# A change to a kernel

A Trainium2 kernel in raw Bass. Each change is traced through the code before it is run; then its result is given, and at the end why.

## The inputs

The reference program's inputs, by name, type and shape:

~~~text
x: float32 [128, 64, 128]
adj: float32 [64, 64]
L0_gnn_W1: float32 [128, 128]
L0_gnn_b1: float32 [128]
L0_gnn_W2: float32 [128, 128]
L0_gnn_b2: float32 [128]
L0_ffn_router_w: float32 [8, 128]
L0_ffn_w1: float32 [8, 341, 128]
L0_ffn_w2: float32 [8, 128, 341]
L0_ffn_w3: float32 [8, 341, 128]
L1_gnn_W1: float32 [256, 128]
L1_gnn_b1: float32 [256]
L1_gnn_g1: float32 [256]
L1_gnn_be1: float32 [256]
L1_gnn_W2: float32 [128, 256]
L1_gnn_b2: float32 [128]
L1_gnn_g2: float32 [128]
L1_gnn_be2: float32 [128]
L1_ffn_Wr: float32 [128, 8]
L1_ffn_W1s: float32 [128, 512]
L1_ffn_b1s: float32 [512]
L1_ffn_W2s: float32 [512, 128]
L1_ffn_b2s: float32 [128]
L1_ffn_W1p: float32 [8, 128, 512]
L1_ffn_b1p: float32 [8, 512]
L1_ffn_W2p: float32 [8, 512, 128]
L1_ffn_b2p: float32 [8, 128]
~~~

## The kernel

This version passes the check below. Parts that the changes do not touch are left out, as marked.

~~~python
import numpy as np
import concourse.bass as bass
from concourse import mybir
from contextlib import ExitStack
F32 = mybir.dt.float32
I32 = mybir.dt.int32
U32 = mybir.dt.uint32
ALU = mybir.AluOpType
ACT = mybir.ActivationFunctionType
AX = mybir.AxisListType
N = 64
P = 128
D = 128
STEPS = N - 2
HALF = N // 2
POINTS = (16, 28, 28)
MOST = max(POINTS)
PASSES = len(POINTS)
REFINE = 3
BIG = 1e15
ND, NP, NA = 12, 6, 5
LEVELS = 6
EARLY_SUMS = 108
SCALE_AT = 9
LATE_SUMS = 2 * N + 1 - EARLY_SUMS
C_ID = 0
C_ONE = C_ID + P
C_LOW = C_ONE + P
C_FLIP = C_LOW + N
C_PAIR = C_FLIP + N
C_GRID = C_PAIR + P
C_PT = C_GRID + POINTS[0]
C_DOWN = C_PT + MOST
C_J = C_DOWN + N
C_THR = C_J + 1
C_COLS = C_THR + N
def constants():
    c = np.zeros((P, C_COLS), np.float32)
    i = np.arange(P)
    c[:, C_ID:C_ID + P] = np.eye(P)
# ... lines 41 to 51 left out
    def __init__(self, eng, sem):
        self.eng, self.sem, self.n = eng, sem, 0
    def inc(self, ins):
        self.n += 1
        ins.then_inc(self.sem, 1)
        return self.n
    def chain(self, ins):
        self.eng.wait_ge(self.sem, self.inc(ins))
        return self.n
class Events:
    MADE = dict(
# ... lines 63 to 71 left out
    def __init__(self, S):
        self.sem = {name: S(f"eig_{engine}_event") for engine, names in self.MADE.items() for name in names}
        self.place = {name: i + 1 for names in self.MADE.values() for i, name in enumerate(names)}
    def on(self, name):
        return self.sem[name], 1
    def at(self, name):
        return self.sem[name], self.place[name]
def eig_memory(sb, wide):
    m = {}
    for name, shape in dict(
        A=[N, N], AT=[P, N], rowsum=[P, 4], dinv=[P, 4], dd=[P, N], L=[N, N], H=[N, N],
        Ah=[P, N], QT=[N, N], Q=[N, N], c=[N, 8], AI=[N, 2 * N],
        T=[N, N], QA=[N, N], B=[N, N], VR=[N, N], VRT=[N, N], hjunk=[N, N], SS=[N, N], VV=[N, N], YY=[N, N], F=[N, N],
        PA=[N, N], PAT=[N, N], PB=[N, N], PBT=[N, N], WA=[N, N], WB=[N, N], YTN=[N, N],
        TB=[P, N], EB=[P, N], NE2=[P, N], lim=[P, 8], xs=[P, MOST], RC=[P, MOST], cnt=[P, MOST], below=[N, P],
        JX=[P, MOST], SG=[P, 4 * MOST],
        TX1=[P, N], PV1=[P, N],
        PVC=[P, N], DM=[N, N], g=[N, N], g2=[N, N], onehot=[N, N], rf=[N, N], rb=[N, N], zf=[N, N], zb=[N, N],
        Z=[N, N], ZT=[N, N], sq=[N, N], zc=[N, 8],
        X=[N, N], XT=[N, N], R=[N, N], AX=[N, N], LD=[N, N], den=[N, N], num=[N, N], E0=[N, N], mask=[N, N], GR=[N, N], sq2=[N, N], den2=[N, N], inv=[N, N], NEB=[N, N], picks=[N, 2], chosen=[P, MOST],
        W=[N, N], sg=[N, 12], sc=[N, 24], UT2=[N, P],
    ).items():
        m[name] = sb("eg_" + name, shape)
    size = HALF * MOST
    m["picks"] = m["picks"].bitcast(U32)
# ... lines 97 to 102 left out
def at_step(k):
    trailing = N - 1 - k
    return trailing, trailing - 1
def tridiagonal_vector(nc, dve, S, E, C, m, ps):
    V, c, SS = nc.vector, m["c"], m["SS"]
    hd, hp, ha = S("hh_dve"), S("hh_pe"), S("hh_act")
    A = m["AI"][:, N:2 * N]
# ... lines 110 to 115 left out
        def done(n):
            dve.wait_ge(hd, k * ND + n)
# ... lines 118 to 150 left out
def tridiagonal_tensor(nc, pe, S, E, C, m, ps):
    T = nc.tensor
    hd, hp = S("hh_dve"), S("hh_pe")
    A = m["AI"][:, N:2 * N]
# ... lines 155 to 157 left out
        def from_column(out, rows, col, rhs):
            T.matmul(out, A[0:rows, col:col + 1].to_broadcast([rows, N]), rhs, start=True, stop=True).then_inc(hp, 1)
# ... lines 160 to 169 left out
def tridiagonal_scalar(nc, act, S, E, C, m, ps, t):
    F = nc.scalar
# ... lines 172 to 194 left out
def basis_tensor(nc, pe, S, E, C, m, ps):
    T = nc.tensor
# ... lines 197 to 233 left out
CHAIN = 2 + 4 * (HALF - 1)
def sect_at(p):
    return sum(CHAIN + (10 if n == 0 else 8 if n + 1 < PASSES else 6) for n in range(p))
def sections_vector(nc, dve, S, E, C, m, ps, t, rest):
    V = nc.vector
    TB, NE2, lim = m["TB"], m["NE2"], m["lim"]
    sect = S("sect_dve")
    for p, points in enumerate(POINTS):
        done = [sect_at(p)]
        TX, PV = m["TX"][p], m["PV"][p]
        xs, RC, JX, cnt = (m[n][:, 0:points] for n in ("xs", "RC", "JX", "cnt"))
        def link(ins):
            done[0] += 1
            ins.then_inc(sect, 1)
            dve.wait_ge(sect, done[0])
        places = C[:, C_PT:C_PT + points] if p else C[:, C_GRID:C_GRID + points]
        link(V.tensor_scalar(xs, places, lim[:, 4:5], lim[:, 3:4], ALU.mult, ALU.add))
        if p:
            dve.wait_ge(S("sect_sign"), p * HALF)
        link(V.tensor_tensor(TX, TB[:, 0:HALF].unsqueeze(2).to_broadcast([P, HALF, points]),
                             xs.unsqueeze(1).to_broadcast([P, HALF, points]), ALU.subtract))
        last = TX[:, 0, :]
        halves = (slice(0, points // 2), slice(points // 2, points))
        def step(ins):
            done[0] += 1
            ins.then_inc(sect, 1)
        for i in range(1, HALF):
# ... lines 261 to 269 left out
            if p == 1 and i == SCALE_AT:
                first_norm_scale(nc, dve, rest, S, E, t)
        dve.wait_ge(sect, done[0])
        link(V.reciprocal(RC[0:N, :], last[0:N, :]))
# ... lines 274 to 295 left out
def sections_scalar(nc, act, S, E, m, t):
    SG = m["SG"].rearrange("p (w q) -> p w q", w=4)
# ... lines 298 to 315 left out
def sections_tensor(nc, pe, S, E, C, m, ps):
    T = nc.tensor
    pair = C[:, C_PAIR:C_PAIR + P]
    SG = m["SG"].rearrange("p (w q) -> p w q", w=4)
# ... lines 320 to 334 left out
def eig_vector(nc, dve, S, E, C, m, ps, t, rest):
    UB, UTB, AHB = t["UB"], t["UTB"], t["AHB"]
    V = nc.vector
# ... lines 338 to 340 left out
    A, AT = m["A"], m["AT"]
# ... lines 342 to 386 left out
    SS, AI, F = m["SS"], m["AI"], m["F"]
# ... lines 388 to 417 left out
    ch(V.tensor_scalar(lim[:, 4:5], lim[:, 2:3], 2.0 / (N * POINTS[0] + 1), None, ALU.mult))
    sections_vector(nc, dve, S, E, C, m, ps, t, rest)
    TX, PV, RC = m["TX1"], m["PV1"], m["RC"]
    points = POINTS[-1]
# ... lines 422 to 425 left out
    a = own.inc(V.copy_predicated(m["PICK"], m["chosen"].unsqueeze(1).to_broadcast([P, HALF - 1, points]),
                                  m["PV"][-1][:, 1:HALF, :]))
    V.scalar_tensor_tensor(out=m["JX"][:, 0:points], in0=m["xs"][:, 0:points], scalar=1.0, in1=RC[:, 0:points], op0=ALU.mult,
                           op1=ALU.mult, accum_out=lim[:, 6:7]).then_inc(*E.on("lam_ready"))
    dve.wait_ge(own.sem, a)
# ... lines 431 to 440 left out
    DF, DM, NEB = m["PVC"][0:N, :], m["DM"], m["NEB"]
# ... lines 442 to 467 left out
    Z = m["Z"]
# ... lines 469 to 478 left out
    cuts, after = slice(15, 48, 16), slice(16, 49, 16)
# ... lines 480 to 569 left out
def eig_tensor(nc, pe, S, E, C, m, ps):
    T = nc.tensor
    ident, ones, flip = C[0:N, C_ID:C_ID + N], C[0:N, C_ONE:C_ONE + P], C[0:N, C_FLIP:C_FLIP + N]
    twice = C[0:N, C_PAIR:C_PAIR + P]
    def mm(out, lhsT, rhs):
        return T.matmul(out, lhsT, rhs, start=True, stop=True)
# ... lines 576 to 616 left out
    pe.wait_ge(*E.at(f"x_ready{REFINE}"))
    mm(ps[0][0:N, 0:N], m["X"][:, :], m["Q"][:, :]).then_inc(*E.on("w_ready"))
    pe.wait_ge(*E.at("ut_ready"))
    mm(ps[1][:, 0:N], m["UT2"][:, :], ident).then_inc(*E.on("blocks_ready"))
    mm(ps[2][:, 0:N], twice, m["UT2"][:, 0:N]).then_inc(*E.on("turned_blocks_ready"))
def eig_pool(nc, pool, S, m):
    pool.wait_ge(S("sect_dve"), sect_at(1))
    nc.gpsimd.memset(m["PICK"], 0.0).then_inc(S("sect_blank"), 1)
def eig_scalar(nc, act, S, E, C, m, ps, t):
    act.wait_ge(S("const_in"), 16)
    act.wait_ge(*E.at("deg_ready"))
    act.wait_ge(S("eig_dve"), 1)
    nc.scalar.activation(m["c"][:, 2:4], m["c"][:, 0:2], ACT.Sqrt).then_inc(*E.on("deg_root"))
    tridiagonal_scalar(nc, act, S, E, C, m, ps, t)
    basis_scalar(nc, act, S, E, m, ps)
    sections_scalar(nc, act, S, E, m, t)
    act.wait_ge(*E.at("znorm2"))
    nc.scalar.activation(m["zc"][:, 3:4], m["zc"][:, 2:3], ACT.Sqrt).then_inc(*E.on("znorm"))
    act.wait_ge(*E.at("turned_blocks_ready"))
    nc.scalar.copy(t["UTB"][0:N, 0:N], ps[2][0:N, 0:N]).then_inc(S("ut_half"), 1)
    nc.scalar.copy(t["UTB"][N:P, N:P], ps[2][N:P, 0:N]).then_inc(*E.on("ut_blocks"))
TILES = 16
PAIRS = 4
TOK = PAIRS * P
E8 = 8
HID0 = 341
CH0 = [(0, 128), (128, 128), (256, 85)]
CH1 = 4
EPS = 1e-5
GQ = 8
GROUPS = N // GQ
GT = GQ // PAIRS
TS = 256
TOKENS = TILES * TOK
NT = (2 * TOKENS + E8 * (TS - 1)) // TS
CAP = TOKENS + TS
ROW = P + 2
NOWHERE = 1 << 20
WB = (2 * HID0 + 3 * P, 2 * CH1 * P + CH1)
WST = (WB[0], WB[1] + P)
WSH = 2 * CH1 * P + CH1 + P
CHUNKS = (3, CH1)
BLOCKS = 10
SPLIT = (True, True)
PURE = -(-(TOKENS - E8 * (TS - 1)) // TS)
FIRSTS = (TOKENS + E8 * (TS - 1)) // TS
EARLY = 54
RING = 18
EACH = 8
ZERO = E8 * CAP * ROW // (P * BLOCKS)
K_TRI = 0
K_W8 = K_TRI + P
K_RESET = K_W8 + E8 * GQ
K_CARRY = K_RESET + 2 * E8 * GQ
K_BASE = K_CARRY + E8
K_IOTA = K_BASE + E8
K_J = K_IOTA + 32
K_J256 = K_J + 1
K_R2 = K_J256 + 1
K_OFF = K_R2 + 2
K_COLS = K_OFF + E8
def route_constants():
    c = np.zeros((P, K_COLS), np.float32)
    i = np.arange(P)
    c[:, K_TRI:K_TRI + P] = i[:, None] < i[None, :]
    c[:, K_W8:K_W8 + E8 * GQ] = np.repeat(E8 - np.arange(E8), GQ)
    c[:, K_RESET:K_RESET + 2 * E8 * GQ] = np.tile(np.arange(GQ) > 0, 2 * E8)
    c[0, K_CARRY:K_CARRY + E8] = CAP * np.arange(E8)
    c[:, K_BASE:K_BASE + E8] = CAP * np.arange(E8)
    c[:, K_IOTA:K_IOTA + 32] = TS * np.arange(32)
    c[:, K_J] = i
    c[:, K_J256] = TS * i
    c[:, K_R2] = 2 * i
    c[:, K_R2 + 1] = 2 * i + 1
    c[:, K_OFF:K_OFF + E8] = np.arange(E8)
    return c
SM = {}
def small_layout():
    at = 0
    for name, n in dict(w1g0=P, w2g0=P, b1g0=1, wr0=E8, wr1=E8, w1g1=2 * P, b1g1=2, w2g1=2 * P, b2g1=1, g1=2, be1=2,
                        g2=1, be2=1, b2row=TOK).items():
        SM[name] = (at, at + n)
        at += n
    return at
SMALL = small_layout()
def group(ap):
    return ap.rearrange("p (e q) -> p q e", e=E8)
def by_expert(ap):
    return ap.rearrange("p (e q) -> p e q", q=GQ)
def per_q(ap):
    return ap.unsqueeze(2).to_broadcast([P, GQ, E8])
ROUTED = dict(lg=TILES, lg_free=GROUPS, carried=GROUPS, rank=GROUPS, slots=2 * GROUPS, shift=GROUPS, gap=GROUPS, exp=2 * GROUPS,
              picked=GROUPS, gates=GROUPS, total=1, limits=1, limit_row=1, first=1)
SENT = [16 * N if split else 32 * N for split in SPLIT]
def due(s, lag):
    g, rest = divmod(s - lag, GT)
    return [g] if rest == 0 and 0 <= g < GROUPS else []
class Router:
    def __init__(self, nc, S, K, t, ps, layer):
        self.nc, self.S, self.K, self.t, self.layer = nc, S, K, t, layer
        self.split = SPLIT[layer]
        self.ways = 2 if self.split else 1
        self.lg, self.rank = ps[5][:, 0:E8 * GQ], ps[7][:, 0:self.ways * E8 * GQ]
        self.total, self.limit = ps[5][:, 256:256 + self.ways * E8], ps[5][:, 272:272 + NT]
    def s(self, name):
        return self.S(f"route_{name}")
    def past(self, name, n):
        return ROUTED[name] * self.layer + n
    def logits(self, pe, tile, xT):
        g = tile // GT
        if tile % GT == 0 and g >= 1:
            pe.wait_ge(self.s("lg_free"), self.past("lg_free", g))
        for q in range(PAIRS):
            at = (tile % GT) * PAIRS + q
            ins = self.nc.tensor.matmul(group(self.lg)[:, at, :], xT[:, q * P:(q + 1) * P],
                                        self.t[f"wr{self.layer}"], start=True, stop=True)
        ins.then_inc(self.s("lg"), 1)
# ... lines 734 to 767 left out
    def marks(self):
        r = self.t["rt"]
        return r["o"] if self.split else r["s"]
    def exp(self, act, g):
        s, c = self.s, self.t["rc"]
        if self.layer == 0:
            act.wait_ge(s("shift"), self.past("shift", g + 1))
            self.nc.scalar.activation(self.t["rt"]["x"], self.t["rt"]["x"], ACT.Exp).then_inc(s("exp"), 1)
        act.wait_ge(s("gap"), self.past("gap", g + 1))
        self.nc.scalar.activation(c["e2"], c["d"], ACT.Exp).then_inc(s("exp"), 1)
    def count(self, pe, g):
        T, r = self.nc.tensor, self.t["rt"]
        ones = self.t["ones"]
        pe.wait_ge(self.s("picked"), self.past("picked", g + 1))
        if g >= 1:
            pe.wait_ge(self.s("slots"), self.past("slots", 2 * g))
        T.matmul(self.rank, self.K[:, K_TRI:K_TRI + P], self.marks(), start=True, stop=False)
        T.matmul(self.rank, ones, r["e"][:, 0:self.ways * E8 * GQ], start=False, stop=True).then_inc(self.s("rank"), 1)
# ... lines 786 to 798 left out
    def gates(self, dve, own, g):
# ... lines 800 to 809 left out
        own.chain(V.reciprocal(c["m1"], c["mx"]))
        V.tensor_copy(self.t["pay"][:, qs, P + 1], c["m1"]).then_inc(own.sem, 1); own.n += 1
        own.chain(V.tensor_tensor(self.t["gate2"][:, qs], c["m1"], c["e2"], ALU.mult))
        V.nop().then_inc(s("gates"), 1)
    def scatter(self, pool, g, xs, ready):
        pool.wait_ge(self.s("slots"), self.past("slots", 2 * (g + 1)))
        pool.wait_ge(self.s("gates"), self.past("gates", g + 1))
        ready(g)
        for q in range(g * GQ, (g + 1) * GQ):
            self.send(q, 0, xs).then_inc(self.s("sent"), 16)
    def mark_second(self, pool):
        self.all_sent(pool)
        self.nc.gpsimd.iota(self.t["payi"][:, :, P], pattern=[[1, N]], base=TOKENS, channel_multiplier=N
                            ).then_inc(self.s("marked"), 1)
        self.nc.gpsimd.tensor_copy(self.t["pay"][:, :, P + 1], self.t["gate2"]).then_inc(self.s("marked"), 1)
        pool.wait_ge(self.s("marked"), 2 * (self.layer + 1))
    def send(self, q, k, xs):
        return self.nc.gpsimd.indirect_dma_start(
            out=xs, out_offset=bass.IndirectOffsetOnAxis(ap=self.t["slot"][:, k, q:q + 1], axis=0),
            in_=self.t["pay"][:, q, :], in_offset=None, bounds_check=E8 * CAP - 1, oob_is_err=False)
    def all_sent(self, eng):
        eng.wait_ge(self.s("sent"), sum(SENT[:self.layer + 1]))
    def table(self, dve, own):
        V, K, c, S, s = self.nc.vector, self.K, self.t["rc"], self.S, self.s
# ... lines 834 to 838 left out
        def by_part(ap):
            return ap.rearrange("p (k e) -> p k e", e=E8)
        def each_part(ap):
            return ap.unsqueeze(1).to_broadcast([P, parts, E8])
# ... lines 843 to 883 left out
    def real_rows(self, dve, own):
        V, K, s = self.nc.vector, self.K, self.s
        dve.wait_ge(s("limit_row"), self.past("limit_row", 1))
        for h in range(2):
            own.chain(V.tensor_scalar(self.t["real"][:, :, h], self.limit, K[:, K_R2 + h:K_R2 + h + 1],
                                      None, ALU.is_gt))
    def second_slots(self, own, ahead, base, step, look):
        V, second = self.nc.vector, self.t["second"]
        look = look.rearrange("p (q e) -> p q e", e=E8)
        own.inc(V.tensor_copy(step[:, 0:1], ahead[:, 0:1]))
        own.inc(V.tensor_tensor(step[:, 1:E8], ahead[:, 1:E8], ahead[:, 0:E8 - 1], ALU.subtract))
        own.chain(V.tensor_tensor(look, second.unsqueeze(2).to_broadcast([P, N, E8]),
                                  base.unsqueeze(1).to_broadcast([P, N, E8]), ALU.is_ge))
        own.chain(V.tensor_tensor(look, look, step.unsqueeze(1).to_broadcast([P, N, E8]), ALU.mult))
        own.chain(V.tensor_reduce(self.t["after"], look, AX.X, ALU.add))
        V.tensor_tensor(self.t["slot"][:, 1, :], second, self.t["after"], ALU.add).then_inc(self.s("second"), 1)
    def sum_counts(self, pe):
        s = self.s
        pe.wait_ge(s("carried"), self.past("carried", GROUPS))
        self.nc.tensor.matmul(self.total, self.t["ones"], self.t["carry"][:, GROUPS, :], start=True,
                              stop=True).then_inc(s("total"), 1)
    def spread_limits(self, pe):
        s = self.s
        pe.wait_ge(s("limits"), self.past("limits", 1))
        self.nc.tensor.matmul(self.limit, self.t["ones"], self.t["tb"]["diag"][:, 0:NT], start=True,
                              stop=True).then_inc(s("limit_row"), 1)
def pairs(ap):
    return ap.rearrange("p (q d) -> p q d", q=PAIRS)
def norm_sums(V, dve, own, t, x, eps_sem):
    for q in range(PAIRS):
        n = own.inc(V.bn_stats(t["bn"][:, q, :], x[:, q, :]))
    dve.wait_ge(own.sem, n)
    for q in range(PAIRS):
        n = own.inc(V.bn_aggr(t["mv"][:, q, :], t["bn"][:, q, :]))
    dve.wait_ge(own.sem, n)
    V.tensor_scalar(t["sd"][:, 0, :], t["mv"][:, :, 1], EPS, None, ALU.add).then_inc(eps_sem, 1)
# ... lines 920 to 938 left out
def first_norm_root(nc, act, S, E, t):
    A, l = nc.scalar, t["l1"]
    act.wait_ge(S("l1_sq"), N)
    A.activation(l["var"], l["sq"], ACT.Copy, scale=1.0 / D, bias=EPS).then_inc(*E.on("l1_var"))
    act.wait_ge(*E.at("l1_var"))
    A.activation(l["root"], l["var"], ACT.Sqrt).then_inc(*E.on("l1_root"))
def first_norm_scale(nc, dve, own, S, E, t):
    V, l = nc.vector, t["l1"]
    dve.wait_ge(*E.at("l1_root"))
    own.chain(V.reciprocal(l["inv"], l["root"]))
    V.tensor_tensor(l["off"], l["nm"], l["inv"], ALU.mult).then_inc(*E.on("l1_scale"))
def first_norm_apply(nc, act, S, E, t, q):
    l = t["l1"]
    if q == 0:
        act.wait_ge(*E.at("l1_scale"))
    nc.scalar.activation(t["mixed"][:, q, 0:P], t["X"][:, q, :], ACT.Identity, bias=l["off"][:, q:q + 1],
                         scale=l["inv"][:, q:q + 1]).then_inc(S("l1_done"), 1)
A0_STEPS = TILES + 5
def gnn0_pe(nc, pe, S, E, t, ps, route):
    T = nc.tensor
    for s in range(A0_STEPS):
        if s < TILES:
# ... lines 961 to 968 left out
            for q in range(PAIRS):
                ins = T.matmul(ps[0][:, q * P:(q + 1) * P], t["mixed"][:, s * PAIRS + q, 0:P], t["UB"], start=True, stop=True)
            ins.then_inc(S("a0_agg"), 1)
        for g in due(s, GT + 4):
            route.count(pe, g)
# ... lines 974 to 981 left out
        if 3 <= s < TILES + 3:
# ... lines 983 to 985 left out
            for q in range(PAIRS):
                ins = T.transpose(ps[4][:, q * P:(q + 1) * P], t["pay"][:, (s - 3) * PAIRS + q, 0:P], t["ident"])
            ins.then_inc(S("a0_t"), 1)
        if s < TILES:
# ... lines 990 to 1001 left out
def gnn0_act(nc, act, S, t, ps, route):
    A = nc.scalar
    act.wait_ge(S("small_in"), 16)
    for s in range(A0_STEPS):
# ... lines 1006 to 1008 left out
        if s < TILES:
            act.wait_ge(S("a0_agg"), s + 1)
            if s >= 2:
                act.wait_ge(S("a0_h"), s - 1)
# ... lines 1013 to 1023 left out
        if s < TILES:
            act.wait_ge(S("a0_h"), s + 1)
            if s >= 2:
                act.wait_ge(S("a0_o"), s - 1)
            A.activation(t["gh"][s % 2], ps[1][:, :], ACT.Relu, bias=t["b1g0"]).then_inc(S("a0_gh"), 1)
        for g in due(s, GT + 3):
            route.exp(act, g)
def gnn0_dve(nc, dve, own, S, t, ps, route):
    V, X = nc.vector, t["X"]
    dve.wait_ge(S("a0_rows"), 1)
    V.tensor_copy(t["rows"], ps[6][:, 0:1]).then_inc(S("a0_rows_out"), 1)
    dve.wait_ge(S("cleared"), 16 * BLOCKS)
    for s in range(A0_STEPS):
        if 2 <= s < TILES + 2:
            T = s - 2
            dve.wait_ge(S("a0_root"), T + 1)
            own.chain(V.reciprocal(t["sd"][:, 2, :], t["sd"][:, 1, :]))
            for q in range(PAIRS):
                ins = V.tensor_scalar(t["pay"][:, T * PAIRS + q, 0:P], X[:, T * PAIRS + q, :], t["mv"][:, q, 0:1],
                                      t["sd"][:, 2, q:q + 1], ALU.subtract, ALU.mult)
            ins.then_inc(S("a0_xh2"), 1)
        for g in due(s, GT + 3):
            route.choose(dve, own, g)
        for g in due(s, GT + 4):
            route.place(dve, own, g)
            route.gates(dve, own, g)
        if 1 <= s <= TILES:
            T = s - 1
            xt = X[:, T * PAIRS:(T + 1) * PAIRS, :]
            dve.wait_ge(S("a0_out"), s)
            dve.wait_ge(S("a0_pre"), s)
            if T >= 1:
                dve.wait_ge(S("a0_xh2"), T)
            V.tensor_tensor(xt, xt, pairs(ps[3][:, :]), ALU.add).then_inc(S("a0_xadd"), 1)
            dve.wait_ge(S("a0_xadd"), T + 1)
            norm_sums(V, dve, own, t, xt, S("a0_var"))
def clear_rows(nc, pool, S, zeros, xs):
    nc.gpsimd.memset(zeros, 0.0).then_inc(S("zeros"), 1)
    pool.wait_ge(S("zeros"), 1)
    pool.wait_ge(S("x_in"), 32)
    blocks = xs.rearrange("r c -> (r c)").rearrange("(n p x) -> n p x", p=P, x=ZERO)
    for n in range(BLOCKS):
        pool.dma_start(blocks[n], zeros).then_inc(S("cleared"), 16)
    pool.wait_ge(S("cleared"), 16 * BLOCKS)
def mark_first(nc, pool, S, t, layer):
    nc.gpsimd.iota(t["payi"][:, :, P], pattern=[[1, N]], base=0, channel_multiplier=N).then_inc(S("ids"), 1)
    pool.wait_ge(S("ids"), layer + 1)
def gnn0_pool(nc, pool, S, t, route, xs):
    mark_first(nc, pool, S, t, 0)
    pool.wait_ge(S("a0_rows_out"), 1)
    pool.wait_ge(S("small_in"), 16)
    nc.gpsimd.tensor_scalar(t["b2mixed"], t["b2row"], t["rows"], None, ALU.mult).then_inc(S("a0_b2"), 1)
    pool.wait_ge(S("a0_b2"), 1)
    pool.wait_ge(S("l1_done"), N)
    for T in range(TILES):
        xt = t["X"][:, T * PAIRS:(T + 1) * PAIRS, :]
        nc.gpsimd.tensor_tensor(xt, xt, pairs(t["b2mixed"]), ALU.add).then_inc(S("a0_pre"), 1)
    def ready(g):
        pool.wait_ge(S("a0_xh2"), GT * (g + 1))
    for g in range(GROUPS):
        route.scatter(pool, g, xs, ready)
def uses(slot, ways):
    return len(range(slot, NT, ways))
FIRST_LAYER = dict(w=NT, t=NT, xt=NT, goal=NT, ys=NT, freed=NT - 3, up=3 * NT, hs=3 * NT, hh=3 * NT,
                   down=NT)
FIRST_LAYER.update({f"xin{i}": 16 * uses(i, 4) for i in range(4)})
FIRST_LAYER.update({f"back{i}": 32 * uses(i, 3) for i in range(3)})
def experts_sp(nc, sp, S, t, route, xs, planes):
    layer = route.layer
    s = lambda n: S(f"tile_{n}")
    past = lambda name, n: FIRST_LAYER[name] * layer + n
    route.all_sent(sp)
    sp.wait_ge(S("route_first"), layer + 1)
    for j in range(NT):
        if route.split and j == PURE:
            sp.wait_ge(S("route_sent_second"), 16 * N * sum(SPLIT[:layer + 1]))
        at = sp.value_load(t["first"][j:j + 1, 0:1], min_val=0, max_val=E8 * CAP - TS)
        if j >= 4:
            sp.wait_ge(s("t"), past("t", j - 3))
            sp.wait_ge(s("goal"), past("goal", j - 3))
            sp.wait_ge(s("ys"), past("ys", j - 3))
        sp.dma_start(t["xin"][j % 4], xs[bass.ds(at, TS), :].rearrange("(p h) c -> p (h c)", h=2)
                     ).then_inc(s(f"xin{j % 4}"), 16)
        if EARLY <= j < EARLY + TILES:
            fetch_early(sp, S, t, planes, layer, j - EARLY)
def experts_pool(nc, pool, S, t, route, xs, planes):
    layer = route.layer
    s = lambda n: S(f"tile_{n}")
    past = lambda name, n: FIRST_LAYER[name] * layer + n
    def give_back(j):
        pool.wait_ge(s("goal"), past("goal", j + 1))
        if j >= 3:
            pool.wait_ge(s(f"back{j % 3}"), past(f"back{j % 3}", 32 * (j // 3)))
            pool.nop().then_inc(s("freed"), 1)
        pool.wait_ge(s("ys"), past("ys", j + 1))
        for h in range(2):
            nc.gpsimd.indirect_dma_start(
                out=planes, out_offset=bass.IndirectOffsetOnAxis(ap=t["goal"][:, j * 2 + h:j * 2 + h + 1], axis=0),
                in_=t["ysb"][j % RING][:, h, :], in_offset=None, bounds_check=2 * TOKENS - 1, oob_is_err=False,
            ).then_inc(s(f"back{j % 3}"), 16)
    j = 0
    if route.split:
        pool.wait_ge(S("route_second"), sum(SPLIT[:layer + 1]))
        route.mark_second(pool)
        for q in range(N):
            route.send(q, 1, xs).then_inc(S("route_sent_second"), 16)
            if q % EACH == EACH - 1:
                give_back(j)
                j += 1
    for j in range(j, NT):
        give_back(j)
def experts_dve(nc, dve, own, S, t, ps, route):
# ... lines 1136 to 1138 left out
    V, W = nc.vector, t["W"]
    def weights(j):
        expert = dve.value_load(t["expert"][j:j + 1, 0:1], min_val=0, max_val=E8 - 1)
        if j >= 2:
            dve.wait_ge(s("down"), past("down", j - 1))
        if layer == 1:
            if j >= 2:
                dve.wait_ge(s("biased"), j - 1)
            V.tensor_copy(t["wst"][j % 2][:, WB[1]:WST[1]], t["b2p"][:, bass.ds(expert * P, P)]).then_inc(s("b2"), 1)
        V.tensor_copy(t["wst"][j % 2][:, 0:WB[layer]], W[:, bass.ds(expert * WB[layer], WB[layer])]).then_inc(s("w"), 1)
    def turned(j):
        dve.wait_ge(s(f"xin{j % 4}"), past(f"xin{j % 4}", 16 * (j // 4 + 1)))
        V.copy_predicated(t["goal"][:, 2 * j:2 * j + 2], t["real"][:, j, :],
                          t["xini"][j % 4].rearrange("p (h c) -> p h c", h=2)[:, :, P]).then_inc(s("goal"), 1)
        dve.wait_ge(s("t"), past("t", j + 1))
        if j >= 2:
            dve.wait_ge(s("down"), past("down", j - 1))
        V.tensor_copy(t["xte"][j % 2], ps[6][:, 0:TS]).then_inc(s("xt"), 1)
# ... lines 1157 to 1198 left out
def experts_act(nc, act, S, t, ps, layer):
    s = lambda n: S(f"tile_{n}")
    past = lambda name, n: FIRST_LAYER[name] * layer + n
    A = nc.scalar
    n_c = CHUNKS[layer]
    for j in range(NT):
        for c in range(n_c):
            n = n_c * j + c
            act.wait_ge(s("up"), past("up", n + 1))
            if layer == 0:
                w = CH0[c][1]
                if j >= 1:
                    act.wait_ge(s("hh"), past("hh", n - 2))
                A.activation(t["hs"][c][0:w, :], ps[c][0:w, 0:TS], ACT.Silu).then_inc(s("hs"), 1)
            else:
                if j >= 1:
                    act.wait_ge(s("down"), past("down", j))
                A.activation(t["hh"][c], ps[c][:, 0:TS], ACT.Gelu,
                             bias=t["wst"][j % 2][:, 2 * CH1 * P + c:2 * CH1 * P + c + 1]).then_inc(s("hh"), 1)
def experts_pe(nc, pe, S, t, ps, layer):
    s = lambda n: S(f"tile_{n}")
    past = lambda name, n: FIRST_LAYER[name] * layer + n
    T = nc.tensor
    n_c = CHUNKS[layer]
    def turn_in(j):
        pe.wait_ge(s(f"xin{j % 4}"), past(f"xin{j % 4}", 16 * (j // 4 + 1)))
        if j >= 1:
            pe.wait_ge(s("xt"), past("xt", j))
        for h in range(2):
            ins = T.transpose(ps[6][:, h * P:(h + 1) * P], t["xin"][j % 4][:, h * ROW:h * ROW + P], t["ident"])
        ins.then_inc(s("t"), 1)
    def up(j, c):
# ... lines 1231 to 1242 left out
    def down(j, c):
        n = CH0[c][1] if layer == 0 else P
        at = 2 * HID0 if layer == 0 else CH1 * P
        pe.wait_ge(s("hh"), past("hh", n_c * j + c + 1))
        if c == 0 and j >= 2:
            pe.wait_ge(s("ys"), past("ys", j - 1))
        for h in range(2):
            ins = T.matmul(ps[4 + j % 2][:, h * P:(h + 1) * P], t["hh"][c][0:n, h * P:(h + 1) * P],
                           t["wst"][j % 2][0:n, at + c * P:at + (c + 1) * P], start=(c == 0 and h == 0),
                           stop=(c == n_c - 1 and h == 1))
        if c == n_c - 1:
            ins.then_inc(s("down"), 1)
# ... lines 1255 to 1265 left out
def plane(planes, k, T):
    return planes.rearrange("(k p q) c -> k p q c", k=2, p=P)[k][:, T * PAIRS:(T + 1) * PAIRS, :]
def fetch_early(sp, S, t, planes, layer, T):
    if T == 0:
        sp.wait_ge(S("tile_freed"), FIRST_LAYER["freed"] * layer + FIRSTS)
    if T >= 4:
        sp.wait_ge(S("early_add"), TILES * layer + T - 3)
    sp.dma_start(t["yb"][T], plane(planes, 0, T)).then_inc(S(f"early{T % 4}"), 16)
def fetch_second(sp, S, t, planes, layer):
    sp.wait_ge(S("early_add"), TILES * (layer + 1))
    for w in range(3):
        sp.wait_ge(S(f"tile_back{w}"), 32 * uses(w, 3) * (layer + 1))
    for T in range(TILES):
        if T >= 8:
            sp.wait_ge(S("late_add"), TILES * layer + T - 7)
        sp.dma_start(t["yb"][T], plane(planes, 1, T)).then_inc(S(f"late{T % 8}"), 16)
def add_plane(V, dve, S, t, layer, T, name, lanes):
    xt = t["X"][:, T * PAIRS:(T + 1) * PAIRS, :]
    dve.wait_ge(S(f"{name}{T % lanes}"), 16 * (TILES // lanes * layer + T // lanes + 1))
    V.tensor_tensor(xt, xt, t["yb"][T], ALU.add).then_inc(S(f"{name}_add"), 1)
MIX_STEPS = TILES + 4
def mix_dve(nc, dve, own, S, t):
    V = nc.vector
    for s in range(MIX_STEPS):
# ... lines 1290 to 1292 left out
        if s >= 4:
            T = s - 4
# ... lines 1295 to 1306 left out
def mix_act(nc, act, S, t, ps):
    A = nc.scalar
    for s in range(MIX_STEPS):
# ... lines 1310 to 1312 left out
        if 2 <= s <= TILES + 1:
            T = s - 2
# ... lines 1315 to 1318 left out
        if 1 <= s <= TILES:
            T = s - 1
# ... lines 1321 to 1328 left out
        if 3 <= s <= TILES + 2:
            T = s - 3
# ... lines 1331 to 1334 left out
def mix_pe(nc, pe, S, t, ps):
    T = nc.tensor
# ... lines 1337 to 1352 left out
def batch_norm_dve(nc, dve, own, S, t, n, chunks, stats, gamma, beta, out):
    V = nc.vector
    dve.wait_ge(S(f"bn{n}_stats"), chunks * TILES)
    for c in range(chunks):
        own.chain(V.bn_aggr(t["bmv"][:, c, :], stats[:, c, :]))
    V.tensor_scalar(t["bsd"][:, 0:chunks], t["bmv"][:, 0:chunks, 1], EPS, None, ALU.add).then_inc(S(f"bn{n}_var"), 1)
    dve.wait_ge(S(f"bn{n}_root"), 1)
    own.chain(V.reciprocal(t["bsd"][:, 4:4 + chunks], t["bsd"][:, 2:2 + chunks]))
    own.chain(V.tensor_tensor(out[:, 0, :], t["bsd"][:, 4:4 + chunks], gamma, ALU.mult))
    own.chain(V.tensor_tensor(t["bsd"][:, 6:6 + chunks], t["bmv"][:, 0:chunks, 0], out[:, 0, :], ALU.mult))
    V.tensor_tensor(out[:, 1, :], beta, t["bsd"][:, 6:6 + chunks], ALU.subtract).then_inc(S(f"bn{n}_ready"), 1)
def batch_norm_act(nc, act, S, t, n, chunks):
    act.wait_ge(S(f"bn{n}_var"), 1)
    nc.scalar.activation(t["bsd"][:, 2:2 + chunks], t["bsd"][:, 0:chunks], ACT.Sqrt).then_inc(S(f"bn{n}_root"), 1)
def out_act(nc, act, S, t):
    act.wait_ge(S("bn1_ready"), 1)
    for T in range(TILES):
        if T >= 3:
            act.wait_ge(S("o_mm"), T - 2)
        for c in range(2):
            ins = nc.scalar.activation(t["hid"][T % 3][:, c, :], t["HP"][:, c, T * TOK:(T + 1) * TOK], ACT.Relu,
                                       bias=t["bn1"][:, 1, c:c + 1], scale=t["bn1"][:, 0, c:c + 1])
        ins.then_inc(S("o_hid"), 1)
def out_pe(nc, pe, S, t, ps):
    for T in range(TILES):
        pe.wait_ge(S("o_hid"), T + 1)
        if T >= 3:
            pe.wait_ge(S("o_out"), T - 2)
        for c in range(2):
            ins = nc.tensor.matmul(ps[T % 3][:, :], t["w2g1"][:, c * P:(c + 1) * P], t["hid"][T % 3][:, c, :],
                                   start=(c == 0), stop=(c == 1))
        ins.then_inc(S("o_mm"), 1)
def out_dve(nc, dve, S, t, ps):
    V = nc.vector
    for T in range(TILES):
        tk = slice(T * TOK, (T + 1) * TOK)
        dve.wait_ge(S("o_mm"), T + 1)
        V.tensor_scalar(t["OUT1"][:, tk], ps[T % 3][:, :], t["b2g1"], None, ALU.add).then_inc(S("o_out"), 1)
        dve.wait_ge(S("o_out"), T + 1)
        V.bn_stats(t["bno"][:, 0, T * 6:(T + 1) * 6], t["OUT1"][:, tk]).then_inc(S("bn2_stats"), 1)
A1_STEPS = TILES + 7
LAG = 6
RATE = 6
UNITS = 2 * CH1 * TILES
A1_STEPS = 3 + -(-UNITS // RATE)
PLACED = TILES + 3
def units(s):
    return range(max(0, RATE * (s - 3)), min(UNITS, max(0, RATE * (s - 2))))
def unit(n):
    i, k = divmod(n, 2 * CH1)
    return i, k, k in (0, 1, 3, 5), (0, 1, 0, 2, 1, 3, 2, 3)[k]
def gnn1_pe(nc, pe, S, t, ps, route):
    T = nc.tensor
    def up(i, c):
        n = CH1 * i + c
        if c == 0:
            pe.wait_ge(S("a1_xT"), i + 1)
        if n >= 2:
            pe.wait_ge(S("a1_hh"), n - 1)
        T.matmul(ps[2 + c % 2][:, :], t["WS"][:, c * P:(c + 1) * P], t["x1"][i], start=True,
                 stop=True).then_inc(S("a1_up"), 1)
    def down(i, c):
        pe.wait_ge(S("a1_hh"), CH1 * i + c + 1)
        if c == 0 and i >= 2:
            pe.wait_ge(S("a1_xsh"), i - 1)
        for q in range(PAIRS):
            ins = T.matmul(ps[4 + 2 * (i % 2)][:, q * P:(q + 1) * P], t["sh"][c][:, q * P:(q + 1) * P],
                           t["WS"][:, (CH1 + c) * P:(CH1 + c + 1) * P], start=(c == 0 and q == 0),
                           stop=(c == CH1 - 1 and q == PAIRS - 1))
        if c == CH1 - 1:
            ins.then_inc(S("a1_down"), 1)
    def shared(n):
        i, k, rising, c = unit(n)
        if rising:
            up(i, c)
        else:
            down(i, c)
    pe.wait_ge(S("w1_in"), 32)
    for s in range(A1_STEPS):
# ... lines 1432 to 1447 left out
        if 2 <= s < TILES + 2:
# ... lines 1449 to 1452 left out
            for q in range(PAIRS):
                ins = T.transpose(ps[1][:, q * P:(q + 1) * P], t["pay"][:, i * PAIRS + q, 0:P], t["ident"])
            ins.then_inc(S("a1_t2"), 1)
        for n in todo[2:4]:
# ... lines 1457 to 1462 left out
def gnn1_act(nc, act, S, t, ps, route):
    A = nc.scalar
    def gelu(n):
        i, k, rising, c = unit(n)
        if not rising:
            return
        n = CH1 * i + c
        act.wait_ge(S("a1_up"), n + 1)
        if i >= 1:
            act.wait_ge(S("a1_down"), i)
        A.activation(t["sh"][c], ps[2 + c % 2][:, :], ACT.Gelu,
                     bias=t["WS"][:, 2 * CH1 * P + c:2 * CH1 * P + c + 1]).then_inc(S("a1_hh"), 1)
# ... lines 1475 to 1491 left out
def gnn1_dve(nc, dve, own, S, t, ps, route):
    V, X = nc.vector, t["X"]
    def affine(T):
        if T >= 2:
            dve.wait_ge(S("a1_t1"), T - 1)
        V.tensor_scalar(t["mgm"][T % 2], t["OUT1"][:, T * TOK:(T + 1) * TOK], t["bn2"][:, 0, 0:1], t["bn2"][:, 1, 0:1],
                        ALU.mult, ALU.add).then_inc(S("a1_gm"), 1)
    def add_shared(i):
        xt = X[:, i * PAIRS:(i + 1) * PAIRS, :]
        dve.wait_ge(S("a1_xh"), i + 1)
        dve.wait_ge(S("a1_down"), i + 1)
        V.tensor_tensor(xt, xt, pairs(ps[4 + 2 * (i % 2)][:, :]), ALU.add).then_inc(S("a1_xsh"), 1)
    dve.wait_ge(S("bn2_ready"), 1)
    affine(0)
    for s in range(A1_STEPS):
        if s + 1 < TILES:
            affine(s + 1)
        if 1 <= s <= TILES:
            T = s - 1
            dve.wait_ge(S("a1_root"), s)
            own.chain(V.reciprocal(t["sd"][:, 2, :], t["sd"][:, 1, :]))
            for q in range(PAIRS):
                ins = V.tensor_scalar(t["pay"][:, T * PAIRS + q, 0:P], X[:, T * PAIRS + q, :], t["mv"][:, q, 0:1],
                                      t["sd"][:, 2, q:q + 1], ALU.subtract, ALU.mult)
            ins.then_inc(S("a1_xh"), 1)
# ... lines 1517 to 1544 left out
    for n in units(A1_STEPS - 1):
        i, k, rising, c = unit(n)
        if k == 2 * CH1 - 1:
            add_shared(i)
def gnn1_pool(nc, pool, S, t, route, xs):
    pool.wait_ge(S("bn2_ready"), 1)
    mark_first(nc, pool, S, t, 1)
    def ready(g):
        pool.wait_ge(S("a1_xh"), GT * (g + 1))
    for g in range(GROUPS):
        route.scatter(pool, g, xs, ready)
def last_dve(nc, dve, S, t):
    V = nc.vector
    for T in range(TILES):
        dve.wait_ge(S("early_add"), TILES + T + 1)
        add_plane(V, dve, S, t, 1, T, "late", 8)
def last_store(pool, S, t, out):
    for T in range(TILES):
        qs = slice(T * PAIRS, (T + 1) * PAIRS)
        pool.wait_ge(S("late_add"), TILES + T + 1)
        pool.dma_start(out[:, qs, :], t["X"][:, qs, :]).then_inc(S("stored"), 16)
    pool.wait_ge(S("stored"), 16 * TILES)
def build(nc, d, out, scratch):
    with ExitStack() as ctx:
        def sb(name, shape):
            return ctx.enter_context(nc.sbuf_tensor(name, shape, F32))
        sems = {}
        def S(name):
            if name not in sems:
                sems[name] = ctx.enter_context(nc.semaphore(name))
            return sems[name]
        xs, planes = scratch
        ps = [ctx.enter_context(nc.psum_tensor(f"bank{i}", [P, 512], F32)) for i in range(8)]
        C = sb("consts", [P, C_COLS])
        K = sb("kroute", [P, K_COLS])
        small = sb("small", [P, SMALL])
        X = sb("X", [P, N, D])
        U1 = sb("u1", [P, TOKENS])
        PAY = sb("pay", [P, 2 * N * ROW])
        W = sb("wreg", [P, E8 * WB[1] + WSH])
        assert E8 * WB[0] <= E8 * WB[1] + WSH
        work = sb("work", [P, 10 * TOK])
        t = dict(X=X, W=W, ident=C[:, C_ID:C_ID + P], ones=C[:, C_ONE:C_ONE + P])
        for name, (a, b) in SM.items():
            t[name] = small[:, a:b]
        for name in ("UB", "UTB", "AHB"):
            t[name] = sb(name, [P, P])[:, :]
        t["pay"], t["mixed"] = [PAY[:, k * N * ROW:(k + 1) * N * ROW].rearrange("p (q r) -> p q r", r=ROW) for k in range(2)]
        t["payi"] = PAY[:, :].bitcast(I32)[:, 0:N * ROW].rearrange("p (q r) -> p q r", r=ROW)
        t["HP"] = PAY[:, 0:2 * TOKENS].rearrange("p (c t) -> p c t", c=2)
        t["OUT1"] = U1[:, :]
        t["yb"] = [pairs(U1[:, T * TOK:(T + 1) * TOK]) for T in range(TILES)]
        t["WS"] = W[:, E8 * WB[1]:E8 * WB[1] + WSH]
        r = sb("rt", [P, 11 * E8 * GQ])
        t["rt"] = {n: r[:, k * E8 * GQ:(k + 1) * E8 * GQ] for k, n in enumerate(("a", "b", "x", "s", "lg", "o1", "o2"))}
        t["rt"].update({n: r[:, k * E8 * GQ:(k + 2) * E8 * GQ] for n, k in (("o", 5), ("i", 7), ("e", 9))})
        r = sb("rc", [P, 6 * GQ])
        t["rc"] = {n: r[:, k * GQ:(k + 1) * GQ] for k, n in enumerate(("m1", "m2", "mx", "d", "e2", "z"))}
        ways = [2 if split else 1 for split in SPLIT]
        carry = sb("carry", [P, sum(ways) * (GROUPS + 1) * E8])
        slot = ctx.enter_context(nc.sbuf_tensor("slot", [P, 2, 2, N], I32))
        ints = ctx.enter_context(nc.sbuf_tensor("ints", [P, 2, 2], I32))
        goal = ctx.enter_context(nc.sbuf_tensor("goal", [P, 2, 2 * NT], I32))
        real = ctx.enter_context(nc.sbuf_tensor("real", [P, 2, 2 * NT], U32))
        r = sb("tb", [P, 8 * 3 * E8 + P + 1])
        t["tb"] = {n: r[:, k * 3 * E8:(k + 1) * 3 * E8] for k, n in enumerate(("n", "k", "end", "start", "u", "m", "e", "f"))}
        t["tb"]["diag"] = r[:, 24 * E8:24 * E8 + P]
        t["tb"]["v"] = r[:, 24 * E8 + P:24 * E8 + P + 1]
        t["bn"], t["mv"], t["sd"] = sb("bn", [P, PAIRS, 6]), sb("mv", [P, PAIRS, 2]), sb("sd", [P, 3, PAIRS])
        nm = sb("norm", [P, 2, 2, PAIRS])
        t["norm"] = [nm[:, w, :, :] for w in range(2)]
        t["bnh"], t["bno"] = sb("bnh", [P, 2, TILES * 6]), sb("bno", [P, 1, TILES * 6])
        t["bmv"], t["bsd"], t["bn1"], t["bn2"] = sb("bmv", [P, 2, 2]), sb("bsd", [P, 8]), sb("bn1", [P, 2, 2]), sb("bn2", [P, 2, 1])
        at = [0]
        def room(region, n):
            at[0] += n
            return region[:, at[0] - n:at[0]]
        def take(n):
            return room(work, n)
        at[0] = N * ROW
        t["wst"] = [room(PAY, WST[1]) for _ in range(2)]
        xin = [room(PAY, 2 * ROW) for _ in range(4)]
        t["xin"], t["xini"] = xin, [a.bitcast(I32) for a in xin]
        for name, n in dict(xte=2, hh=4, hs=3).items():
            t[name] = [room(PAY, TS) for _ in range(n)]
        t["ysb"] = [work[:, k * TS:(k + 1) * TS].rearrange("p (h c) -> p h c", h=2) for k in range(RING)]
        t["yt"] = [room(PAY, TS).rearrange("p (h c) -> p h c", h=2) for _ in range(2)]
        t["b2p"] = room(PAY, E8 * P)
        at[0] = 0
        t["mxh"] = [pairs(take(TOK)) for _ in range(2)]
# ... lines 1635 to 1650 left out
        def piece(name, shape):
            w = shape[1]
            spot[0] += w
            return U1[0:shape[0], spot[0] - w:spot[0]]
        m = eig_memory(piece, work)
        assert spot[0] <= 13 * TOK, spot
        def layer_view(layer):
            v = dict(t)
            lo, w = sum(ways[:layer]), ways[layer]
            v["carry"] = carry[:, lo * (GROUPS + 1) * E8:(lo + w) * (GROUPS + 1) * E8].rearrange("p (g e) -> p g e", e=w * E8)
            v["slot"] = slot[:, layer, :, :]
            v["first"], v["expert"] = ints[:, layer, 0:1], ints[:, layer, 1:2]
            v["goal"] = goal[:, layer, :]
            v["real"] = real[:, layer, :].rearrange("p (j h) -> p j h", h=2)
            return v
        views = [layer_view(0), layer_view(1)]
        routes = [Router(nc, S, K, views[k], ps, k) for k in range(2)]
        E = Events(S)
        block = ctx.enter_context(nc.Block())
        @block.sync
        def _(sp):
            sp.dma_start(C[:, :], d["consts"]).then_inc(S("const_in"), 16)
            sp.dma_start(m["A"], d["adj"]).then_inc(S("adj_in"), 16)
            sp.dma_start(m["AT"][0:N, :], d["adjT"]).then_inc(S("adj_in"), 16)
            sp.dma_start(m["AT"][N:P, :], d["adjT"]).then_inc(S("adj_in"), 16)
            for h in range(2):
                sp.dma_start(X[h * N:(h + 1) * N, :, :],
                             d["x"].rearrange("(p two) n d -> two n p d", two=2)[h]).then_inc(S("x_in"), 16)
            sp.dma_start(small[:, :], d["small"]).then_inc(S("small_in"), 16)
            sp.dma_start(K[:, :], d["kroute"]).then_inc(S("kroute_in"), 16)
            sp.dma_start(W[:, 0:E8 * WB[0]], d["w0"]).then_inc(S("w0_in"), 16)
            experts_sp(nc, sp, S, views[0], routes[0], xs, planes[0])
            fetch_second(sp, S, t, planes[0], 0)
            sp.wait_ge(S("tile_w"), NT)
            sp.dma_start(W[:, 0:E8 * WB[1]], d["w1"]).then_inc(S("w1_in"), 16)
            sp.dma_start(t["WS"], d["ws"]).then_inc(S("w1_in"), 16)
            sp.wait_ge(S("o_hid"), TILES)
            sp.dma_start(t["b2p"], d["b2p"]).then_inc(S("b2p_in"), 16)
            experts_sp(nc, sp, S, views[1], routes[1], xs, planes[1])
            fetch_second(sp, S, t, planes[1], 1)
        @block.tensor
        def _(pe):
            eig_tensor(nc, pe, S, E, C, m, ps)
            pe.wait_ge(S("kroute_in"), 16)
            gnn0_pe(nc, pe, S, E, t, ps, routes[0])
            routes[0].sum_counts(pe)
            routes[0].spread_limits(pe)
            experts_pe(nc, pe, S, views[0], ps, 0)
            mix_pe(nc, pe, S, t, ps)
            out_pe(nc, pe, S, t, ps)
            gnn1_pe(nc, pe, S, t, ps, routes[1])
            experts_pe(nc, pe, S, views[1], ps, 1)
        @block.vector
        def _(dve):
            own = Count(dve, S("dve_own"))
            eig_vector(nc, dve, S, E, C, m, ps, t, own)
            dve.wait_ge(S("small_in"), 16)
            dve.wait_ge(S("kroute_in"), 16)
            for layer in range(2):
                w = 2 if SPLIT[layer] else 1
                own.chain(nc.vector.tensor_copy(views[layer]["carry"][:, 0, :].rearrange("p (k e) -> p k e", e=E8),
                                                K[:, K_CARRY:K_CARRY + E8].unsqueeze(1).to_broadcast([P, w, E8])))
            gnn0_dve(nc, dve, own, S, t, ps, routes[0])
            routes[0].table(dve, own)
            routes[0].real_rows(dve, own)
            experts_dve(nc, dve, own, S, views[0], ps, routes[0])
            mix_dve(nc, dve, own, S, t)
            batch_norm_dve(nc, dve, own, S, t, 1, 2, t["bnh"], t["g1"], t["be1"], t["bn1"])
            out_dve(nc, dve, S, t, ps)
            batch_norm_dve(nc, dve, own, S, t, 2, 1, t["bno"], t["g2"], t["be2"], t["bn2"])
            gnn1_dve(nc, dve, own, S, t, ps, routes[1])
            experts_dve(nc, dve, own, S, views[1], ps, routes[1])
            last_dve(nc, dve, S, t)
        @block.scalar
        def _(act):
            eig_scalar(nc, act, S, E, C, m, ps, t)
            gnn0_act(nc, act, S, t, ps, routes[0])
            experts_act(nc, act, S, views[0], ps, 0)
            mix_act(nc, act, S, t, ps)
            batch_norm_act(nc, act, S, t, 1, 2)
            out_act(nc, act, S, t)
            batch_norm_act(nc, act, S, t, 2, 1)
            gnn1_act(nc, act, S, t, ps, routes[1])
            experts_act(nc, act, S, views[1], ps, 1)
        @block.gpsimd
        def _(pool):
            clear_rows(nc, pool, S, PAY[:, 0:ZERO], xs)
            eig_pool(nc, pool, S, m)
            gnn0_pool(nc, pool, S, t, routes[0], xs)
            experts_pool(nc, pool, S, views[0], routes[0], xs, planes[0])
            pool.wait_ge(S("early_add"), TILES)
            for T in range(TILES):
                add_plane(nc.gpsimd, pool, S, t, 0, T, "late", 8)
            gnn1_pool(nc, pool, S, t, routes[1], xs)
            experts_pool(nc, pool, S, views[1], routes[1], xs, planes[1])
            last_store(pool, S, t, out)
def kernel(x, adj, L0_gnn_W1, L0_gnn_b1, L0_gnn_W2, L0_gnn_b2, L0_ffn_router_w, L0_ffn_w1, L0_ffn_w2, L0_ffn_w3,
           L1_gnn_W1, L1_gnn_b1, L1_gnn_g1, L1_gnn_be1, L1_gnn_W2, L1_gnn_b2, L1_gnn_g2, L1_gnn_be2,
           L1_ffn_Wr, L1_ffn_W1s, L1_ffn_b1s, L1_ffn_W2s, L1_ffn_b2s, L1_ffn_W1p, L1_ffn_b1p, L1_ffn_W2p, L1_ffn_b2p):
    import concourse.bacc as bacc
    from concourse.bass_utils import run_bass_kernel_spmd
    A = np.asarray
    def column(a, n=1):
        return A(a).reshape(n, P).T
    def rows(a):
        a = A(a)
        return a.reshape(-1, P, a.shape[-1]).transpose(1, 0, 2).reshape(P, -1)
    small = dict(
        w1g0=A(L0_gnn_W1), w2g0=A(L0_gnn_W2), b1g0=column(L0_gnn_b1), wr0=A(L0_ffn_router_w).T, wr1=A(L1_ffn_Wr),
        w1g1=A(L1_gnn_W1).T, b1g1=column(L1_gnn_b1, 2), w2g1=rows(A(L1_gnn_W2).T), b2g1=column(L1_gnn_b2),
        g1=column(L1_gnn_g1, 2), be1=column(L1_gnn_be1, 2), g2=column(L1_gnn_g2), be2=column(L1_gnn_be2),
        b2row=np.tile(A(L0_gnn_b2).reshape(1, P), (P, PAIRS)),
    )
    w0 = np.zeros((P, E8, WB[0]), np.float32)
    w0[:, :, 0:HID0] = A(L0_ffn_w1).transpose(2, 0, 1)
    w0[:, :, HID0:2 * HID0] = A(L0_ffn_w3).transpose(2, 0, 1)
    for c, (a, w) in enumerate(CH0):
        w0[0:w, :, 2 * HID0 + c * P:2 * HID0 + (c + 1) * P] = A(L0_ffn_w2)[:, :, a:a + w].transpose(2, 0, 1)
    w1 = np.zeros((P, E8, WB[1]), np.float32)
    w1[:, :, 0:CH1 * P] = A(L1_ffn_W1p).transpose(1, 0, 2)
    w1[:, :, CH1 * P:2 * CH1 * P] = A(L1_ffn_W2p).reshape(E8, CH1, P, P).transpose(2, 0, 1, 3).reshape(P, E8, CH1 * P)
    w1[:, :, 2 * CH1 * P:2 * CH1 * P + CH1] = A(L1_ffn_b1p).reshape(E8, CH1, P).transpose(2, 0, 1)
    ws = np.concatenate([A(L1_ffn_W1s), rows(L1_ffn_W2s), column(L1_ffn_b1s, CH1),
# ... lines 1774 to 1781 left out
    d = {k[3:]: nc.dram_tensor(k, v.shape, F32, kind="ExternalInput").ap() for k, v in arrays.items()}
    out = nc.dram_tensor("out", (N, P, D), F32, kind="ExternalOutput").ap()
    xs = nc.dram_tensor("rows", (E8 * CAP, ROW), F32).ap()
    planes = [nc.dram_tensor(f"planes{n}", (2 * TOKENS, D), F32).ap() for n in range(2)]
    build(nc, d, out.rearrange("q r d -> r q d"), (xs, planes))
    r = run_bass_kernel_spmd(nc, [arrays], core_ids=[0])
    return r.results[0]["out"].reshape(2 * N, N, D)
~~~

## The check

Each version is built for the chip and then run in the instruction-level simulator with its race detector on. The run must end, and the outputs must be finite and agree with the reference within bounds. A version can fail by a data race, a semaphore race, a deadlock, NaN or inf, wrong values, a read of memory that it has not written, or a refusal by the build. The simulator fills memory that was never written with NaN and refuses most reads of bytes that still belong to an earlier tile.

## Change 1, to the kernel above

~~~diff
--- before.py
+++ after.py
@@ -650,13 +650,13 @@
 TOKENS = TILES * TOK
 NT = (2 * TOKENS + E8 * (TS - 1)) // TS
 CAP = TOKENS + TS
-ROW = P + 2
+ROW = P + 16
 NOWHERE = 1 << 20
 WB = (2 * HID0 + 3 * P, 2 * CH1 * P + CH1)
 WST = (WB[0], WB[1] + P)
 WSH = 2 * CH1 * P + CH1 + P
 CHUNKS = (3, CH1)
-BLOCKS = 10
+BLOCKS = 11
 SPLIT = (True, True)
 PURE = -(-(TOKENS - E8 * (TS - 1)) // TS)
 FIRSTS = (TOKENS + E8 * (TS - 1)) // TS
@@ -664,6 +664,7 @@
 RING = 18
 EACH = 8
 ZERO = E8 * CAP * ROW // (P * BLOCKS)
+PAY_COLS = 16640
 K_TRI = 0
 K_W8 = K_TRI + P
 K_RESET = K_W8 + E8 * GQ
@@ -1069,7 +1070,6 @@
     nc.gpsimd.iota(t["payi"][:, :, P], pattern=[[1, N]], base=0, channel_multiplier=N).then_inc(S("ids"), 1)
     pool.wait_ge(S("ids"), layer + 1)
 def gnn0_pool(nc, pool, S, t, route, xs):
-    mark_first(nc, pool, S, t, 0)
     pool.wait_ge(S("a0_rows_out"), 1)
     pool.wait_ge(S("small_in"), 16)
     nc.gpsimd.tensor_scalar(t["b2mixed"], t["b2row"], t["rows"], None, ALU.mult).then_inc(S("a0_b2"), 1)
@@ -1078,6 +1078,8 @@
     for T in range(TILES):
         xt = t["X"][:, T * PAIRS:(T + 1) * PAIRS, :]
         nc.gpsimd.tensor_tensor(xt, xt, pairs(t["b2mixed"]), ALU.add).then_inc(S("a0_pre"), 1)
+    pool.wait_ge(S("a0_agg"), 2)
+    mark_first(nc, pool, S, t, 0)
     def ready(g):
         pool.wait_ge(S("a0_xh2"), GT * (g + 1))
     for g in range(GROUPS):
@@ -1580,7 +1582,7 @@
         small = sb("small", [P, SMALL])
         X = sb("X", [P, N, D])
         U1 = sb("u1", [P, TOKENS])
-        PAY = sb("pay", [P, 2 * N * ROW])
+        PAY = sb("pay", [P, PAY_COLS])
         W = sb("wreg", [P, E8 * WB[1] + WSH])
         assert E8 * WB[0] <= E8 * WB[1] + WSH
         work = sb("work", [P, 10 * TOK])
@@ -1589,7 +1591,8 @@
             t[name] = small[:, a:b]
         for name in ("UB", "UTB", "AHB"):
             t[name] = sb(name, [P, P])[:, :]
-        t["pay"], t["mixed"] = [PAY[:, k * N * ROW:(k + 1) * N * ROW].rearrange("p (q r) -> p q r", r=ROW) for k in range(2)]
+        t["pay"] = PAY[:, 0:N * ROW].rearrange("p (q r) -> p q r", r=ROW)
+        t["mixed"] = PAY[:, PAY_COLS - N * P:PAY_COLS].rearrange("p (q r) -> p q r", r=P)
         t["payi"] = PAY[:, :].bitcast(I32)[:, 0:N * ROW].rearrange("p (q r) -> p q r", r=ROW)
         t["HP"] = PAY[:, 0:2 * TOKENS].rearrange("p (c t) -> p c t", c=2)
         t["OUT1"] = U1[:, :]
~~~

### Trace

1. The hunks, in order.
- Constants: `ROW` goes 130 to 144 and `BLOCKS` 10 to 11, which moves `ZERO`, DRAM `xs`, `pay`, `payi` and `xin`. `PAY_COLS = 16640` is new.
- `gnn0_pool`: `mark_first` moves behind the `a0_pre` loop and a new wait on `a0_agg` at 2.
- `build`: `PAY` takes `PAY_COLS`; `pay` is columns 0:9216 with pitch 144; `mixed` is columns 8448:16640 with pitch 128.

2. Does `PAY` grow? Before, 2 * 64 * 130 = 16640 columns; now 16640. SBUF use is unchanged. `HP` needs 16384 and fits.

3. Do the clearing blocks tile `xs`? `CAP` = 8448, so `E8 * CAP * ROW` = 67584 * 144 = 9732096. Divided by 128 * 11 = 1408 this is exactly 6912 = `ZERO`. Blocks 0 to 10 cover every element, and both waits use `16 * BLOCKS` = 176. The memset writes `PAY[:, 0:6912]`, below `mixed` at 8448, so the two do not meet.

4. Do the expert buffers still fit? `at[0] = N * ROW` = 9216. Two `wst` of 1156 reach 11528; four `xin` of 288 reach 12680; nine `TS` buffers reach 14984; two `yt` reach 15496; `b2p` of 1024 reaches 16520. That is below 16640.

5. `pay` and `mixed` overlap on 8448:9216. In `mixed` that is q 0 to 5; in `pay` it begins inside q = 58 (8352:8496). Can the iota destroy live `mixed` data? At q = 58 it writes column 58 * 144 + 128 = 8480, inside `mixed` q = 0. The matmuls read `mixed` q 0..3 at s = 0 and 4..7 at s = 1, each ending in `ins.then_inc(S("a0_agg"), 1)`. The Trainium skill states that matmuls complete in program order. So `pool.wait_ge(S("a0_agg"), 2)` closes this hazard.

6. Can that wait hang? DVE needs `a0_pre` for its step 1, and all 16 increments are issued before the new wait. In the printed lines only Pool waits on `ids`. Scatter sits behind `mark_first` on the same queue. No cycle appears in the printed lines; part of `gnn0_pe` is left out.

7. Normalized values reach `pay` q 56..59 at T = 14, DVE step 16, behind `a0_root` 15. That root follows the addition of tile 14, gated by `a0_out` at 15, long after aggregation of tiles 0 and 1. The left-out middle of `gnn0_pe` joins `a0_agg` to `a0_out`; nothing printed contradicts that chain. `gates` for group 7 comes at step 20, later still.

8. Are the wide row shapes consistent? The load `"(p h) c -> p (h c)"` gives [128, 288], matching `xin`. `turn_in` uses `h * ROW`, and `turned` splits 288 into two rows of 144 and takes column `P`. Tokens and ids are found at the new pitch.

9. Who writes every byte the scatter reads? `send` uses `in_=self.t["pay"][:, q, :]`, now 144 columns. The `tensor_scalar` writes 0:128, the iota writes 128, and `gates` writes `P + 1` = 129. At pitch 130 those filled the row. Now columns 130:144 have no producer under the name `pay`.

10. Does another name fill that tail? For q = 0 it is 130:144, zeroed by the memset. For q = 47 it is 6898:6912, ending exactly at `ZERO`. For q = 48 it is 7042:7056, outside the memset. For q = 57 it is 8338:8352, still below `mixed` at 8448. For q = 58 it is 8482:8496, inside old `mixed` data; q = 63 likewise. So q 48 to 57 have fourteen columns each without a writer. `eig_memory` pieces come from `U1` and `work`; expert rooms begin at 9216; `HP` is written only in the later mix stage. No printed line covers 7042:8352 beyond columns 0:130 of each row.

11. Is the tail really read? Group 6 sends q 48..55 and group 7 sends 56..63, with first-choice slots addressing real rows. The indirect DMA at q = 48 therefore reads 7042:7056 in layer 0 on every schedule. Later consumers printed take only columns 0:128 and 128, with the gate at 129, so the NaN filler copied into `xs` has no printed path into arithmetic. Wrong output is unlikely; the unwritten read itself remains.

12. Layer 1 finds those bytes filled by `HP`, and `mark_first` there follows `bn2_ready`, which follows all `o_hid` work. The `b2p` load also waits on `o_hid` at 16. Neither adds a fault.

13. Weighing: space, clearing and the moved iota close. The certain fault is the layer-0 scatter of q 48 to 57 reading row padding that nothing wrote. The forecast is a failure for an uninitialized read, met at group 6's first send; the remaining doubt is whether a plain copy of unused filler is reported.

Verdict before the run: it reads memory that it has not written, or goes out of bounds (chance of passing: 27 in 100).

### Result

The version read memory that it had not written, or went out of bounds.

~~~text
RuntimeError: Attempt to read data for sbuf tensor pay (id: 11) accessed memory that's partially uninitialized
~~~

## Trying a fix

Step 13 found this fault: the message names `pay`, whose rows q 48 to 57 keep columns 130:144 unwritten because the memset ends at 6912. The repair must write 7042:8352 before layer 0's scatter, without touching `mixed` at 8448; widening the memset does both.

~~~diff
--- before.py
+++ after.py
@@ -1065,5 +1065,5 @@
     blocks = xs.rearrange("r c -> (r c)").rearrange("(n p x) -> n p x", p=P, x=ZERO)
     for n in range(BLOCKS):
-        pool.dma_start(blocks[n], zeros).then_inc(S("cleared"), 16)
+        pool.dma_start(blocks[n], zeros[:, 0:ZERO]).then_inc(S("cleared"), 16)
     pool.wait_ge(S("cleared"), 16 * BLOCKS)
 def mark_first(nc, pool, S, t, layer):
@@ -1738,5 +1738,5 @@
         @block.gpsimd
         def _(pool):
-            clear_rows(nc, pool, S, PAY[:, 0:ZERO], xs)
+            clear_rows(nc, pool, S, PAY[:, 0:PAY_COLS - N * P], xs)
             eig_pool(nc, pool, S, m)
             gnn0_pool(nc, pool, S, t, routes[0], xs)
~~~

The memset now covers 0:8448, so rows 48 to 57 are filled; rows 58 to 63 take their tails from `mixed`, ordered by `l1_done`. The DMA slice keeps 6912 columns per block. Pool's wait on `zeros` and DVE's wait on `cleared` order the wider write before the `pay` writers. SBUF use and increments stay the same. The remaining risk is the order of reuse where `pay` overlaps `mixed`, which partly rests on left-out lines. Chance of passing: 82 in 100.

The patched version passed the check.

The run confirms that the wider memset supplies the missing bytes; the patched version was not run on a chip. The patch gives those bytes a writer and keeps the whole change. No printed consumer uses the bytes, so on the printed lines the patch satisfies the check and mends no output. "must write 7042:8352" is too wide: within it only columns 130:144 of each row lacked a writer. The cost is a memset over 8448 columns instead of 6912 before the clearing DMAs. The doubt about left-out lines did not show as a fault in this run.

## Why change 1 failed

A DMA that copies whole rows reads their padding too, so each padding byte needs a writer before the copy, whether or not a consumer uses it. The rule comes from the check, which fails a read of memory that was not written. Before the change `ROW = P + 2` left no tail. On a chip the filler would travel to `xs` and `xin`, but the printed consumers take only columns 0:128 and the id at 128, so on the printed lines only the checker objects; the reader of the gate at 129 is among the left-out lines (not run on a chip).

The trace in hindsight. The forecast was right. Steps 9 to 11 decided it, and their numbers hold when recounted, as does the room total 16520 of step 4. Steps 6 and 7 leaned in part on the left-out middle of `gnn0_pe`; the patched version keeps that wait and the moved iota and passes, which settles both in the simulator. The result also settles the doubt of step 13: a plain copy of unused filler is reported.

To carry over. When a row pitch grows and a DMA copies whole rows, list the writers of every padding column for each row, and check where any clear that the padding relies on ends against the first row it leaves out.
